# Transformer layer: rotary attention and gated channel-mix feed-forward over 32 sequences

A Trainium2 kernel in raw Bass, and a series of changes to it. Each change is traced through the code, then its result is given.

The kernel runs one transformer layer over 32 sequences as a software pipeline. `steps` unrolls the steps below 2 and from 28 on, and runs those between in a loop of two steps per trip; in step b the engines work on sequences from b-2 to b+3. SP loads inputs, stores the rotated q and k parts to the DRAM tensor `scratch`, and reloads them as stacked high and low rows into the double-buffered `q_st` and `k_st`. PE computes row-maximum scores, transposed scores, value products and dense products into two-bank PSUM tensors; ACT evaluates Exp, Tanh and copies, while DVE and Pool take maxima, normalisation, rotation and residuals. Semaphores order all of it, most of them counted per sequence through `Seq.count`.

## The inputs

The reference program's inputs, by name, type and shape:

~~~text
L0_attn_x: float32 [32, 512, 256]
L0_attn_Wq: float32 [256, 256]
L0_attn_Wk: float32 [256, 256]
L0_attn_Wv: float32 [256, 256]
L0_attn_Wu: float32 [256, 256]
L0_attn_bu: float32 [256]
L0_ffn_W_r: float32 [256, 256]
L0_ffn_W_k: float32 [256, 256]
L0_ffn_W_v: float32 [256, 256]
L0_ffn_mu_r: float32 [256]
L0_ffn_mu_k: float32 [256]
~~~

## The kernel

This version passes the check below. Parts that the changes do not touch are left out, as marked.

~~~python
from contextlib import ExitStack
import concourse.bass as bass
from concourse import mybir
ALU = mybir.AluOpType
ACT = mybir.ActivationFunctionType
AX = mybir.AxisListType
F32 = mybir.dt.float32
F32R = mybir.dt.float32r
BF16 = mybir.dt.bfloat16
P = 128
B, T, C = 32, 512, 256
H, D = 16, 16
HALF = D // 2
CB = C // P
TC = T // P
GH = 4
NG = H // GH
UNITS = NG * TC
SCORES = UNITS * GH
LEAD = 7
COPIES = 3
SROWS = COPIES * D
MROWS = 2
PAIRS = H // 2
VW = D + 1
SLOTS = 2
EPS = 1e-5
FIRST, LAST = -3, B + 1
LOOP_FROM, LOOP_PAIRS = 2, 13
CONSTS = 7
LOOP_TO = LOOP_FROM + 2 * LOOP_PAIRS
class Seq:
    def __init__(self, add, i=None):
        self.add, self.i = add, i
    def plus(self, d):
        return Seq(self.add + d, self.i)
    def active(self):
        return self.i is not None or 0 <= self.add < B
    def index(self, eng):
        return self.add if self.i is None else eng.snap(self.i * 2 + self.add)
    def has(self, per, n):
        return self.i is not None or per * self.add + n > 0
    def count(self, per, n):
        if self.i is None:
            return min(max(per * self.add + n, 0), per * B)
        assert per * self.add + n > 0
        return self.i * (2 * per) + (per * self.add + n)
def layer_kernel(nc, x, wq, wk, wv, wu, bu, w_r, w_k, w_v, mu_r, mu_k, cos_t, sin_t, out):
    scratch = nc.dram_tensor("parts_scratch", [2, 2, 2 * D, H * T], F32)
    with ExitStack() as ctx:
        def sb(name, shape, dt=F32):
            return ctx.enter_context(nc.sbuf_tensor(name, shape, dt))
        def sem(name):
            return ctx.enter_context(nc.semaphore(name))
        ident = sb("ident", [P, P])
        WEIGHTS = ("q", "k", "v", "u", "r", "fk", "fv")
# ... lines 57 to 98 left out
        f_hi = sb("f_hi", [P, CB, T], F32R)
        f_lo = sb("f_lo", [P, CB, T], F32R)
        gate = sb("gate", [P, TC, C])
        st_ps = ctx.enter_context(nc.psum_tensor("st_ps", [P, 2, T], F32))
        s_ps = ctx.enter_context(nc.psum_tensor("s_ps", [P, 2, T], F32))
        pv_ps = ctx.enter_context(nc.psum_tensor("pv_ps", [P, 2, T], F32))
        d_ps = ctx.enter_context(nc.psum_tensor("d_ps", [P, 2, T], F32))
        w_qk_in, w_in, c_in, ident_ok, const_ok = sem("w_qk_in"), sem("w_in"), sem("c_in"), sem("ident_ok"), sem("const_ok")
        wT_ready, w_hi_done, wT_done = sem("wT_ready"), sem("w_hi_done"), sem("wT_done")
        x_in, xres_in, parts_out, stack_in = sem("x_in"), sem("xres_in"), sem("parts_out"), sem("stack_in")
        mrow_in, attn_in, out_stored = sem("mrow_in"), sem("attn_in"), sem("out_stored")
        st_ready, s_ready, pv_done = sem("st_ready"), sem("s_ready"), sem("pv_done")
        xT_ready, qk_ready, v_ready = sem("xT_ready"), sem("qk_ready"), sem("v_ready")
        mt_ready, wu_ready, yT_ready = sem("mt_ready"), sem("wu_ready"), sem("yT_ready")
        k_ready, r_ready, o_ready = sem("k_ready"), sem("r_ready"), sem("o_ready")
        exp_done, xn_done, xnT_done = sem("exp_done"), sem("xn_done"), sem("xnT_done")
        v_done, hi_done = sem("v_done"), sem("hi_done")
        yn_done, ynT_done = sem("yn_done"), sem("ynT_done")
        xnT_split = sem("xnT_split")
# ... lines 118 to 131 left out
        JOBS = [("O", -2, 1, gated, 2, 2), ("V", 1, 0, v_done, 2, 1), ("M", 0, 1, msplit, 8, 4),
# ... lines 133 to 141 left out
        NUMBER = {(name, n): k for k, (name, _, n, *_) in enumerate(JOBS)}
        BANK = {job: k % 2 for job, k in NUMBER.items()}
        DENSE = ["O1", "V0", "V1", "XT", "WU0", "WU1", "Q0", "Q1", "YT", "K0", "K1", "FK0", "FK1", "R0", "R1", "O0"]
        MAX_T = {1: (0, 1), 5: (0, 2), 9: (0, 3), 13: (1, 0)}
# ... lines 146 to 156 left out
        def weight_bank(w):
            return (d_ps, st_ps, s_ps, pv_ps)[w // 2][:, w % 2, :]
        def steps(eng, body, first=FIRST):
            for b in range(first, LOOP_FROM):
                body(Seq(b), b % 2)
            with eng.Fori(0, LOOP_PAIRS) as i:
                for par in range(2):
                    body(Seq(LOOP_FROM + par, i), par)
            for b in range(LOOP_TO, LAST + 1):
                body(Seq(b), b % 2)
        def first(s):
            return s.i is None and s.add == 0
        def head_at(p):
            return PAIRS * (p % 2) + p // 2
        def row_max_at(b, u, j):
            n = GH * (u + LEAD) + j
            return (b, n) if n < SCORES else (b.plus(1), n - SCORES)
        def max_place(n):
            pair, half, qc = n // 8, n % 2, n % 8 // 2
            return half, pair, qc
        block = ctx.enter_context(nc.Block())
        @block.sync
        def _(sp):
            sp.dma_start(xn[:, :, :], x[0].rearrange("(c p) d -> p c d", p=P)).then_inc(x_in, 16)
            for w, src in enumerate((wq, wk, wv, wu, w_r, w_k, w_v)):
                dst, src = probs[:, w // GH, w % GH, :], src.rearrange("(o p) c -> p o c", p=P)
                if WEIGHTS[w] != "u":
                    sp.dma_start(dst.rearrange("p (o c) -> p o c", o=CB), src).then_inc(w_qk_in if w < 2 else w_in, 16)
                    continue
                for e in range(2):
                    for o in range(CB):
                        sp.dma_start(dst.rearrange("p (o i e c) -> p o i e c", o=CB, i=CB, e=2)[:, :, o, e, :],
                                     src.rearrange("p o (e i c) -> p o e i c", e=2, i=CB)[:, :, e, o, :]).then_inc(w_in, 16)
            sp.dma_start(cos_sb[:, :], cos_t).then_inc(c_in, 16)
            sp.dma_start(sin_sb[:, :], sin_t).then_inc(c_in, 16)
            sp.dma_start(bu_sb[:, :], bu.rearrange("(a c) -> a c", a=1).to_broadcast([P, C])).then_inc(c_in, 16)
            for n, mu in enumerate((mu_r, mu_k)):
                for o in range(CB):
                    sp.dma_start(mu_sb[:, n, o:o + 1],
                                 mu[o * P:(o + 1) * P].rearrange("(p a) -> p a", a=1)).then_inc(c_in, 16)
            def carry_wait(b):
                if b.i is not None:
                    sp.sem_inc(sp_passed, 1)
            def step(b, par):
                def store_out():
                    s = b.plus(-2)
                    if s.active():
                        n = s.index(sp)
                        sp.wait_ge(out_done, s.count(2, 2))
                        carry_wait(b)
                        sp.dma_start(out[n].rearrange("(c p) d -> p c d", p=P),
                                     gate[:, :, :]).then_inc(out_stored, 16)
                def load_stacks(go):
                    s = b.plus(1)
                    if not s.active():
                        return
                    if go == 0:
                        sp.wait_ge(parts_out, s.count(32, 32))
                        carry_wait(b)
                        if b.plus(-1).has(SCORES, SCORES):
                            sp.wait_ge(st_ready, b.plus(-1).count(SCORES, SCORES))
                    n = 1 - par
                    for half in range(2):
                        row, cols = 64 * half, slice(half * PAIRS * T, (half + 1) * PAIRS * T)
                        src_q, src_k = scratch[n, 0][:, cols], scratch[n, 1][:, cols]
                        twice = bass.AP(src_q.tensor, src_q.offset, [[H * T, D], [0, 2], [1, PAIRS * T]])
                        both = bass.AP(src_k.tensor, src_k.offset, [[H * T, D], [D * H * T, 2], [1, PAIRS * T]])
                        if go == 0:
                            pieces = ((q_st[n], row, 2 * D, twice), (k_st[n], row, 2 * D, both))
                        else:
                            pieces = ((q_st[n], row + 2 * D, D, src_q[D:2 * D]), (k_st[n], row + 2 * D, D, src_k[0:D]))
                        for dst, at, count, src in pieces:
                            sp.dma_start(dst[at:at + count, :, :].bitcast(F32).rearrange("p h t -> p (h t)"),
                                         src).then_inc(stack_in, 16)
                def move_attn(s, g):
                    if not s.active():
                        return
                    sp.wait_ge(attn_done, s.count(4, g + 1))
                    carry_wait(b)
                    if g == 0:
                        if s.plus(-1).has(2, 2):
                            sp.wait_ge(wu_ready, s.plus(-1).count(2, 2))
                    for j in range(GH):
                        row = P * (g // 2) + 64 * (j % 2) + D * (2 * (g % 2) + j // 2)
                        sp.dma_start(attnT[row % P:row % P + D, row // P, :],
                                     attn[32 * j:32 * j + D, :]).then_inc(attn_in, 16)
                def move_max(s, g):
                    if not s.active():
                        return
                    sp.wait_ge(msplit, s.count(8, 2 * g + 2))
                    dst = q_st[(s.add) % 2]
                    for half in range(2):
                        for m in range(MROWS):
                            row = 64 * half + SROWS + m
                            sp.dma_start(dst[row:row + 1, 2 * g:2 * g + 2, :].bitcast(F32)
                                         .rearrange("p h (c t) -> p (h c) t", c=TC),
                                         mparts[half * 2 * TC:(half + 1) * 2 * TC, m, :].bitcast(F32)).then_inc(mrow_in, 16)
                def load_residual():
                    if b.active():
                        n = b.index(sp)
                        if b.plus(-2).has(2, 2):
                            sp.wait_ge(out_done, b.plus(-2).count(2, 2))
                        carry_wait(b)
                        sp.dma_start(y[par][:, :, :], x[n].rearrange("(c p) d -> p c d", p=P)).then_inc(xres_in, 16)
                def load_x():
                    s = b.plus(3)
                    if s.active():
                        n = s.index(sp)
                        sp.wait_ge(xT_ready, b.plus(2).count(2, 2))
                        carry_wait(b)
                        sp.dma_start(xn[:, :, :], x[n].rearrange("(c p) d -> p c d", p=P)).then_inc(x_in, 16)
                def store_parts(s, half, t):
                    if s.active():
                        sp.wait_ge(sub2, s.count(2, t + 1))
                        carry_wait(b)
                        if s.plus(-2).has(128, 128):
                            sp.wait_ge(stack_in, s.plus(-2).count(128, 128))
                        sp.dma_start(scratch[half, t].rearrange("(k r i) (h c) -> (i h) (k r) c", k=2, r=2, h=H),
                                     parts[:, t, :, :, :].bitcast(F32).rearrange("p k r c -> p (k r) c")).then_inc(parts_out, 16)
                move_attn(b.plus(-1), 3)
                move_max(b, 1)
                store_out()
                store_parts(b.plus(1), 1 - par, 1)
                load_stacks(0)
                load_x()
                load_residual()
                move_max(b, 2)
                load_stacks(1)
                move_attn(b, 0)
                move_max(b, 3)
                move_attn(b, 1)
                move_max(b.plus(1), 0)
                move_attn(b, 2)
                store_parts(b.plus(2), par, 0)
            steps(sp, step, FIRST + 1)
            sp.wait_ge(out_stored, 16 * B)
        @block.gpsimd
        def _(pool):
            nc.gpsimd.memset(ident[:, :], 0.0).then_inc(ident_ok, 1)
# ... lines 296 to 298 left out
            pool.wait_ge(ident_ok, 2)
            nc.gpsimd.memset(mhalf[:, :], -0.5).then_inc(const_ok, 1)
            pool.wait_ge(const_ok, 1)
            def step(b, par):
                def finish():
                    s = b.plus(-2)
                    if s.active():
                        for n in range(2):
                            pool.wait_ge(gated, s.count(2, n + 1))
                            t = gate[:, 2 * n:2 * n + 2, :]
                            nc.gpsimd.tensor_tensor(t, t, y[par][:, 2 * n:2 * n + 2, :], ALU.add).then_inc(out_done, 1)
                def add_bu():
                    s = b.plus(-1)
                    if s.active():
                        pool.wait_ge(xres_in, s.count(16, 16))
                        nc.gpsimd.tensor_tensor(y[1 - par][:, :, :], y[1 - par][:, :, :],
                                                bu_sb[:, :].rearrange("p (a c) -> p a c", a=1)
                                                .to_broadcast([P, TC, C]), ALU.add).then_inc(bu_added, 1)
                def rope_mults(t, r):
                    s = b.plus(2)
                    if s.active() and not first(s):
                        k = 6 * t + 2 * r
                        pool.wait_ge(qk_done, s.count(4, 2 * t + r + 1))
                        if r == 0:
                            if s.plus(-1).has(32, 32):
                                pool.wait_ge(parts_out, s.plus(-1).count(32, 32))
                            nc.gpsimd.tensor_tensor(rot[:, t, 1, :], rope_t[:, 0, :], sin_sb[:, :],
                                                    ALU.mult).then_inc(rope_step, 1)
# ... lines 327 to 335 left out
                def rope_sums(t):
                    s = b.plus(2)
                    if s.active() and not first(s):
                        pool.wait_ge(rope_step, s.count(12, 6 * t + 3))
                        nc.gpsimd.tensor_tensor(rot[:, t, 1, :], rot[:, t, 1, :], rope_t[:, 0, :],
                                                ALU.add).then_inc(rope_step, 1)
                        pool.wait_ge(rope_step, s.count(12, 6 * t + 4))
                        nc.gpsimd.tensor_tensor(rot[:, t, 0, :], rot[:, t, 0, :], rope_t[:, 1, :],
                                                ALU.subtract).then_inc(rope_step, 1)
                def low_parts(t):
                    s = b.plus(2)
                    if s.active() and not first(s):
                        pool.wait_ge(hi_done, s.count(2, t + 1))
                        nc.gpsimd.tensor_tensor(parts[:, t, 1, :, :], rot[:, t, :, :], parts[:, t, 0, :, :],
                                                ALU.subtract).then_inc(sub2, 1)
                def difference(o):
                    s = b.plus(-1)
                    if s.active():
                        pool.wait_ge(ynT_done, s.count(2, o + 1))
                        if s.plus(-1).has(2, o + 1):
                            pool.wait_ge(r_lo_done, s.plus(-1).count(2, o + 1))
                        nc.gpsimd.tensor_tensor(xrT[:, o, :], ynT[:, o, 1:T + 1], ynT[:, o, 0:T],
                                                ALU.subtract).then_inc(diff_done, 1)
                def low_r(o):
                    s = b.plus(-1)
                    if s.active():
                        pool.wait_ge(r_hi_done, s.count(2, o + 1))
                        nc.gpsimd.tensor_tensor(r_lo[:, o, :], xrT[:, o, :], r_hi[:, o, :],
                                                ALU.subtract).then_inc(r_lo_done, 1)
                def low_a(o):
                    s = b.plus(-1)
                    if s.active():
                        pool.wait_ge(a_hi_done, s.count(2, o + 1))
                        nc.gpsimd.tensor_tensor(f_lo[:, o, :], attnT[:, o, :], f_hi[:, o, :],
                                                ALU.subtract).then_inc(a_lo_done, 1)
                def low_f(k, o):
                    s = b.plus(-1)
                    if s.active():
                        pool.wait_ge(f_hi_done, s.count(4, 2 * k + o + 1))
                        nc.gpsimd.tensor_tensor(f_lo[:, o, :], mixT[:, o, :], f_hi[:, o, :],
                                                ALU.subtract).then_inc(f_lo_done, 1)
                def scales(s, n, stat, scale, ve, mean, rs, nm):
                    if s.active():
                        a, z = 2 * n, 2 * n + 2
                        pool.wait_ge(stat, s.count(6, 3 * n + 3))
                        nc.gpsimd.tensor_tensor(rs[:, a:z], ve[:, a:z], mhalf[:, :], ALU.pow).then_inc(scale, 1)
                        pool.wait_ge(scale, s.count(4, 2 * n + 1))
                        nc.gpsimd.tensor_tensor(nm[:, a:z], mean[:, a:z], rs[:, a:z], ALU.mult).then_inc(scale, 1)
                def square(o):
                    s = b.plus(-1)
                    if s.active():
                        pool.wait_ge(relu_done, s.count(2, o + 1))
                        nc.gpsimd.tensor_tensor(mixT[:, o, :], mixT[:, o, :], mixT[:, o, :], ALU.mult).then_inc(ksq_done, 1)
# ... lines 389 to 415 left out
            for n in range(2):
                pool.wait_ge(const_ok, 3 * n + 1)
                nc.gpsimd.memset(v_ext[n][:, :, :], 1.0).then_inc(const_ok, 1)
                for half in range(2):
                    pool.wait_ge(const_ok, 3 * n + 2 + half)
                    nc.gpsimd.memset(k_st[n][64 * half + 32:64 * half + 64, :, :].bitcast(F32), 1.0).then_inc(const_ok, 1)
            pool.wait_ge(const_ok, 7)
            nc.gpsimd.memset(ynT[:, :, 0:1], 0.0).then_inc(const_ok, 1)
            pool.wait_ge(const_ok, 8)
            pool.wait_ge(c_in, 16 * CONSTS)
            steps(pool, step, FIRST + 1)
        @block.scalar
        def _(act):
            def step(b, par):
                def v_evac(n):
                    s = b.plus(1)
                    if s.active():
                        act.wait_ge(v_ready, s.count(2, n + 1))
                        if b.plus(-1).has(UNITS, UNITS):
                            act.wait_ge(pv_done, b.plus(-1).count(UNITS, UNITS))
                        nc.scalar.activation(
                            v_ext[1 - par][:, 2 * n:2 * n + 2, 0:H * VW].rearrange("p c (h d) -> p c h d", h=H)[:, :, :, 0:D],
                            d_ps[:, BANK["V", n], :].rearrange("p (c h d) -> p c h d", c=2, h=H), ACT.Copy).then_inc(v_done, 1)
                def xT_evac(n):
                    s = b.plus(2)
                    if s.active():
                        act.wait_ge(xT_ready, s.count(2, n + 1))
                        if s.plus(-1).has(2, 2):
                            act.wait_ge(v_ready, s.plus(-1).count(2, 2))
                        nc.scalar.activation(xnT_hi[:, n, :], d_ps[:, BANK["XT", n], :], ACT.Copy).then_inc(xnT_done, 1)
                def yT_evac(n):
                    s = b.plus(-1)
                    if s.active():
                        act.wait_ge(yT_ready, s.count(2, n + 1))
                        if s.plus(-1).has(4, 4):
                            act.wait_ge(shift_done, s.plus(-1).count(4, 4))
                        if b.has(NG, 1):
                            act.wait_ge(attn_done, b.count(NG, 1))
                        nc.scalar.activation(ynT[:, n, 1:T + 1], d_ps[:, BANK["YT", n], :], ACT.Copy).then_inc(ynT_done, 1)
                def norm1(c):
                    s = b.plus(2)
                    if s.active():
                        act.wait_ge(ln1_scale, s.count(4, 2 * (c // 2) + 2))
                        nc.scalar.activation(xn[:, c, :], xn[:, c, :], ACT.Identity, scale=rs1[:, c:c + 1],
                                             bias=nm1[:, c:c + 1]).then_inc(xn_done, 1)
                def norm2(n):
                    s = b.plus(-1)
                    if s.active():
                        act.wait_ge(ln2_scale, s.count(4, 2 * n + 2))
                        if s.plus(-1).has(4, 4):
                            act.wait_ge(f_lo_done, s.plus(-1).count(4, 4))
                        for c in (2 * n, 2 * n + 1):
                            nc.scalar.activation(yn[:, c, :], y[1 - par][:, c, :], ACT.Identity, scale=rs2[:, c:c + 1],
                                                 bias=nm2[:, c:c + 1]).then_inc(yn_done, 1)
                def qk_evac(t, r):
                    s = b.plus(2)
                    if s.active():
                        act.wait_ge(qk_ready, s.count(4, 2 * t + r + 1))
                        if s.has(12, 6 * t):
                            act.wait_ge(rope_step, s.count(12, 6 * t))
                        nc.scalar.activation(rope_t[:, r, :], d_ps[:, BANK["QK"[t], r], :],
                                             ACT.Copy).then_inc(qk_done, 1)
                def high(t):
                    s = b.plus(2)
                    if s.active():
                        act.wait_ge(rope_step, s.count(12, 6 * t + 6))
                        nc.scalar.activation(parts[:, t, 0, :, :], rot[:, t, :, :], ACT.Copy).then_inc(hi_done, 1)
                def relu(n):
                    s = b.plus(-1)
                    if s.active():
                        act.wait_ge(k_ready, s.count(2, n + 1))
                        act.wait_ge(f_lo_done, s.count(4, n + 1))
                        nc.scalar.activation(mixT[:, n, :], d_ps[:, BANK["FK", n], :], ACT.Relu).then_inc(relu_done, 1)
                def high_r(o):
                    s = b.plus(-1)
                    if s.active():
                        act.wait_ge(shift_done, s.count(4, 3 + o))
                        if s.plus(-1).has(2, 2):
                            act.wait_ge(r_ready, s.plus(-1).count(2, 2))
                        nc.scalar.activation(r_hi[:, o, :], xrT[:, o, :], ACT.Copy).then_inc(r_hi_done, 1)
                def high_a(o):
                    s = b.plus(-1)
                    if s.active():
                        act.wait_ge(attn_in, s.count(64 * NG, 64 * 2 * (o + 1)))
                        if s.plus(-1).has(2, 2):
                            act.wait_ge(o_ready, s.plus(-1).count(2, 2))
                        nc.scalar.activation(f_hi[:, o, :], attnT[:, o, :], ACT.Copy).then_inc(a_hi_done, 1)
                def high_f(k, o):
                    s = b.plus(-1)
                    if not s.active():
                        return
                    if k == 0:
                        act.wait_ge(shift_done, s.count(4, 1 + o))
                        act.wait_ge(wu_ready, s.count(2, 2))
                    else:
                        act.wait_ge(ksq_done, s.count(2, o + 1))
                        act.wait_ge(k_ready, s.count(2, 2))
                    nc.scalar.activation(f_hi[:, o, :], mixT[:, o, :], ACT.Copy).then_inc(f_hi_done, 1)
                def tanh(n):
                    s = b.plus(-1)
                    if s.active():
                        act.wait_ge(r_ready, s.count(2, n + 1))
                        if s.has(16, 0):
                            act.wait_ge(out_stored, s.count(16, 0))
                        nc.scalar.activation(gate[:, 2 * n:2 * n + 2, :].rearrange("p c d -> p (c d)"),
                                             d_ps[:, BANK["R", n], :], ACT.Tanh, scale=0.5).then_inc(tanh_done, 1)
# ... lines 522 to 524 left out
                          (3, 1): [(high_a, 1)], (3, 2): [(xT_evac, 0)], (3, 3): [(xT_evac, 1)],
                          (6, 0): [(norm2, 0)], (6, 3): [(qk_evac, 0, 0)],
                          (7, 2): [(norm2, 1)], (7, 3): [(qk_evac, 0, 1)], (8, 2): [(yT_evac, 0)],
                          (8, 3): [(yT_evac, 1)], (9, 3): [(qk_evac, 1, 0)], (10, 0): [(high_f, 0, 0)],
                          (10, 1): [(high_f, 0, 1)], (11, 1): [(high, 0)], (10, 3): [(qk_evac, 1, 1)],
                          (11, 0): [(high_r, 0)], (11, 3): [(relu, 0)], (12, 0): [(high_r, 1)],
                          (12, 3): [(relu, 1)], (13, 1): [(high_f, 1, 0)], (13, 3): [(tanh, 0)],
                          (14, 0): [(high_f, 1, 1)], (14, 3): [(tanh, 1)],
                          (15, 2): [(high, 1)]}
                for u in range(UNITS):
                    for j in range(GH):
                        if b.active():
                            n = GH * u + j
                            act.wait_ge(st_ready, b.count(SCORES, n + 1))
                            if j == 0:
                                if b.has(UNITS, u - SLOTS + 1):
                                    act.wait_ge(pv_done, b.count(UNITS, u - SLOTS + 1))
                            nc.scalar.activation(probs[:, u % SLOTS, j, :], st_ps[:, n % 2, :], ACT.Exp,
                                                 scale=float(D) ** -0.5).then_inc(exp_done, 1)
# ... lines 544 to 547 left out
        def _(dve):
            def turned_weight(w, name):
# ... lines 550 to 552 left out
                def places(tile):
                    for o in range(CB):
                        for i in range(CB):
                            if name in ("q", "k"):
                                yield (src[:, o, i, :].rearrange("p (h i r) -> p r i h", i=HALF, r=2),
                                       tile[:, i, :].rearrange("p (r i h) -> p r i h", r=2, h=H)[:, :, :, o * 8:o * 8 + 8])
                            else:
                                yield src[:, o, i, :], tile[:, i, o * P:(o + 1) * P]
                for block, dst in places(w_hi[name]):
                    nc.vector.tensor_scalar(dst, block, scale, None, ALU.mult).then_inc(w_hi_done, 1)
                dve.wait_ge(w_hi_done, 4 * w + 4)
                for (block, dst), (_, high) in zip(places(w_lo[name]), places(w_hi[name])):
# ... lines 565 to 567 left out
                ins.then_inc(wT_done, 1)
            def step(b, par):
                def row_max(u, qc):
                    s, n = row_max_at(b, u, qc)
                    if s.active():
                        half, pair, chunk = max_place(n)
                        col = GH * TC * (pair // 2) + 2 * TC * half + TC * (pair % 2) + chunk
                        dve.wait_ge(s_ready, s.count(SCORES, n + 1))
                        nc.vector.tensor_reduce(mx[:, col:col + 1], s_ps[:, n % 2, :], AX.X, ALU.max).then_inc(max_done, 1)
                def split_max(s, g, half):
# ... lines 578 to 580 left out
                    if half == 0:
                        dve.wait_ge(mt_ready, s.count(4, g + 1))
                        if s.has(64 * NG, 64 * g):
                            dve.wait_ge(mrow_in, s.count(64 * NG, 64 * g))
                        nc.vector.tensor_scalar(mparts[:, 0, :], m, -1.0, None, ALU.mult).then_inc(msplit, 1)
                    else:
                        dve.wait_ge(msplit, s.count(8, 2 * g + 1))
# ... lines 588 to 639 left out
                def stats1_of(n, stage):
                    s = b.plus(3)
                    if s.active():
                        if stage == 0:
                            dve.wait_ge(x_in, s.count(16, 16))
                        layer_stats(s, n, stage, ln1_stat, xn, stats1, mv1, ve1, mean1, xn_done)
                def stats2_of(n, stage):
                    s = b.plus(-1)
                    if s.active():
                        if stage == 0:
                            dve.wait_ge(res_done, s.count(2, n + 1))
                        layer_stats(s, n, stage, ln2_stat, y[1 - par], stats2, mv2, ve2, mean2, yn_done)
                def split_xnT(n):
                    s = b.plus(2)
                    if s.active():
                        dve.wait_ge(xnT_done, s.count(2, n + 1))
                        nc.vector.tensor_tensor(xnT_lo[:, n, :], d_ps[:, BANK["XT", n], :], xnT_hi[:, n, :],
                                                ALU.subtract).then_inc(xnT_split, 1)
# ... lines 658 to 668 left out
                def gate_v(s, n):
                    if s.active():
                        dve.wait_ge(o_ready, s.count(2, n + 1))
                        dve.wait_ge(tanh_done, s.count(2, n + 1))
                        t = gate[:, 2 * n:2 * n + 2, :].rearrange("p c d -> p (c d)")
                        nc.vector.scalar_tensor_tensor(out=t, in0=t, scalar=1.0, in1=d_ps[:, BANK["O", n], :],
                                                       op0=ALU.add, op1=ALU.mult).then_inc(gated, 1)
                def first_rope(t):
# ... lines 677 to 686 left out
                    nc.vector.tensor_tensor(rope_t[:, 1, :], rope_t[:, 1, :], sin_sb[:, :], ALU.mult).then_inc(rope_step, 1)
                    nc.vector.tensor_tensor(rot[:, t, 1, :], rot[:, t, 1, :], rope_t[:, 0, :], ALU.add).then_inc(rope_step, 1)
                    dve.wait_ge(rope_step, k + 4)
                    nc.vector.tensor_tensor(rot[:, t, 0, :], rot[:, t, 0, :], rope_t[:, 1, :],
                                            ALU.subtract).then_inc(rope_step, 1)
                def first_low(t):
                    if not first(b.plus(2)):
                        return
                    dve.wait_ge(hi_done, t + 1)
                    nc.vector.tensor_tensor(parts[:, t, 1, :, :], rot[:, t, :, :], parts[:, t, 0, :, :],
                                            ALU.subtract).then_inc(sub2, 1)
# ... lines 698 to 732 left out
            for w in range(4, 7):
                turned_weight(w, WEIGHTS[w])
            steps(dve, step, FIRST + 2)
        @block.tensor
        def _(pe):
            pe.wait_ge(ident_ok, 2)
            pe.wait_ge(w_qk_in, 16 * 2)
            for w in range(7):
                if w == 2:
                    pe.wait_ge(w_in, 16 * 8)
                src = probs[:, w // GH, w % GH, :].rearrange("p (o c) -> p o c", o=CB)
                for o in range(CB):
                    for i in range(CB):
                        ins = nc.tensor.transpose(weight_bank(w)[:, (o * CB + i) * P:(o * CB + i + 1) * P],
                                                  src[:, o, i * P:(i + 1) * P], ident[:, :])
                ins.then_inc(wT_ready, 1)
            pe.wait_ge(wT_done, 2)
            def step(b, par):
                def score_T(u, j):
                    if not b.active():
                        return
                    g, c = divmod(u, TC)
                    n, p = GH * u + j, GH * g + j
                    row, slot = 64 * (p % 2), p // 2
                    if c == 0 and j == 0:
                        pe.wait_ge(mrow_in, b.count(64 * NG, 64 * (g + 1)))
                    if b.has(SCORES, n - 1):
                        pe.wait_ge(exp_done, b.count(SCORES, n - 1))
                    nc.tensor.matmul(st_ps[:, n % 2, :],
                                     k_st[par][row:row + SROWS + MROWS, slot, c * P:(c + 1) * P],
                                     q_st[par][row:row + SROWS + MROWS, slot, :], start=True, stop=True).then_inc(st_ready, 1)
                def score(u, j):
                    s, n = row_max_at(b, u, j)
                    if not s.active():
                        return
                    half, slot, qc = max_place(n)
                    row, at = 64 * half, s.add % 2
                    if n == 0:
                        pe.wait_ge(stack_in, s.count(128, 128))
                        if first(s):
                            pe.wait_ge(wT_done, 7)
                    if s.has(SCORES, n - 1):
                        pe.wait_ge(max_done, s.count(SCORES, n - 1))
                    nc.tensor.matmul(s_ps[:, n % 2, :], q_st[at][row:row + SROWS, slot, qc * P:(qc + 1) * P],
                                     k_st[at][row:row + SROWS, slot, :], start=True, stop=True).then_inc(s_ready, 1)
                def values(s, half, u):
                    if not s.active():
                        return
                    g, c = divmod(u, TC)
                    pe.wait_ge(exp_done, s.count(SCORES, GH * (u + 1)))
                    if u == 0:
                        pe.wait_ge(v_done, s.count(2, 2))
                    if c == 0 and s.has(3 * NG, 3 * g - 5):
                        pe.wait_ge(norm_step, s.count(3 * NG, 3 * g - 5))
                    for j in range(GH):
                        h = head_at(GH * g + j)
                        ins = nc.tensor.matmul(pv_ps[32 * j:32 * j + 32, g % 2, :], v_ext[half][:, c, VW * h:VW * h + 32],
                                               probs[:, u % SLOTS, j, :], start=(c == 0), stop=(c == TC - 1))
                    ins.then_inc(pv_done, 1)
                def open_bank(name, n):
                    free = bank_reader(b, NUMBER[name, n])
                    if free is not None:
                        pe.wait_ge(free[0], free[1])
                    return d_ps[:, BANK[name, n], :]
                def row_max_T(s, g):
                    if not s.active():
                        return
                    pe.wait_ge(max_done, s.count(SCORES, GH * TC * (g + 1)))
                    w = GH * TC
                    bank = open_bank("M", g)
                    nc.tensor.transpose(bank[0:w, 0:P], mx[:, g * w:(g + 1) * w], ident[:, :]).then_inc(mt_ready, 1)
                def turn(s, name, n, src, src_done, done):
                    if not s.active():
                        return
                    bank = open_bank(name, n)
                    pe.wait_ge(src_done, s.count(4, 4))
                    for c in range(TC):
                        ins = nc.tensor.transpose(bank[:, c * P:(c + 1) * P], src[:, c, n * P:(n + 1) * P], ident[:, :])
                    ins.then_inc(done, 1)
                def products(bank, w, x, first, last):
                    for k, (a, z) in enumerate(((0, 0), (0, 1), (1, 0))):
                        ins = nc.tensor.matmul(bank, w[a], x[z], start=first and k == 0, stop=last and k == 2)
                    return ins
                def channel_rows(s, name, n, i, w, src, src_done, per, k, done):
                    if not s.active():
                        return
                    bank = open_bank(name, n) if i == 0 else d_ps[:, BANK[name, n], :]
                    if i == 0:
                        pe.wait_ge(src_done, s.count(per, k))
                    ins = products(bank, [t[:, i, n * P:(n + 1) * P] for t in w], [t[:, i, :] for t in src],
                                   i == 0, i == CB - 1)
                    if i == CB - 1:
                        ins.then_inc(done, 1)
                def token_rows(s, name, n, m, w, src, src_done, per, k, done):
                    if not s.active():
                        return
                    bank = open_bank(name, n) if m == 0 else d_ps[:, BANK[name, n], :]
                    if m == 0:
                        pe.wait_ge(src_done, s.count(per, k))
                    c = 2 * n + m
                    for i in range(CB):
# ... lines 834 to 838 left out
                def weight(name):
                    return w_hi[name], w_lo[name]
                def dense(u, half):
                    name = DENSE[u]
                    prev = b.plus(-1)
                    if name == "XT":
                        turn(b.plus(2), "XT", half, xn, xn_done, xT_ready)
                    elif name == "YT":
                        turn(prev, "YT", half, yn, yn_done, yT_ready)
                    elif name[:-1] in ("Q", "K"):
                        channel_rows(b.plus(2), name[0], int(name[1]), half,
                                     weight(name[0].lower()), (xnT_hi, xnT_lo), xnT_split, 2, 2, qk_ready)
                    elif name[:-1] == "FK":
                        channel_rows(prev, "FK", int(name[-1]), half, weight("fk"), (f_hi, f_lo), f_lo_done, 4, 2, k_ready)
                    elif name[:-1] == "V":
                        token_rows(b.plus(1), "V", int(name[-1]), half, weight("v"), (xnT_hi, xnT_lo),
                                   xnT_split, 2, 2, v_ready)
                    elif name[:-1] == "WU":
                        token_rows(prev, "WU", int(name[-1]), half, weight("u"), (f_hi, f_lo), a_lo_done, 2, 2, wu_ready)
                    elif name[:-1] == "R":
                        token_rows(prev, "R", int(name[-1]), half, weight("r"), (r_hi, r_lo), r_lo_done, 2, 2, r_ready)
                    elif name[:-1] == "O":
                        token_rows(b.plus(-2) if name == "O1" else prev, "O", int(name[-1]), half, weight("fv"), (f_hi, f_lo), f_lo_done, 4, 4, o_ready)
                for u in range(UNITS):
                    for j in range(GH):
                        score_T(u, j)
                        score(u, j)
                        if j in (1, 2):
                            dense(u, j - 1)
                    if u == 0:
                        values(b.plus(-1), 1 - par, UNITS - 1)
                    else:
                        values(b, par, u - 1)
                    if u in MAX_T:
                        d, g = MAX_T[u]
                        row_max_T(b.plus(d), g)
            for b in range(FIRST, -1):
                step(Seq(b), b % 2)
            pe.wait_ge(wT_done, 4)
            pe.wait_ge(const_ok, 8)
            steps(pe, step, -1)
_INS = ["L0_attn_x", "L0_attn_Wq", "L0_attn_Wk", "L0_attn_Wv", "L0_attn_Wu", "L0_attn_bu",
        "L0_ffn_W_r", "L0_ffn_W_k", "L0_ffn_W_v", "L0_ffn_mu_r", "L0_ffn_mu_k"]
def kernel(**inputs):
# ... lines 883 to 892 left out
    for name, a in [(n, inputs[n]) for n in _INS] + list(tables.items()):
        a = np.ascontiguousarray(a)
        arrays[f"in_{name}_dram"] = a
        args.append(nc.dram_tensor(f"in_{name}_dram", a.shape, mybir.dt.from_np(a.dtype), kind="ExternalInput").ap())
    args.append(nc.dram_tensor("out_0_dram", (B, T, C), F32, kind="ExternalOutput").ap())
# ... lines 898 to 901 left out
~~~

## The check

Each version is built for the chip and then run in the instruction-level simulator with its race detector on. The run must end, and the outputs must be finite and agree with the reference within bounds. A version can fail by a data race (a PSUM bank conflict among them), a semaphore race, a deadlock, NaN or inf, wrong values, a read of memory that it has not written, or a refusal by the build. The simulator fills memory that was never written with NaN and refuses most reads of bytes that still belong to an earlier tile.

## Change 1, to the kernel above

~~~diff
--- before.py
+++ after.py
@@ -167,26 +167,21 @@
         def first(s):
             return s.i is None and s.add == 0
         def head_at(p):
-            return PAIRS * (p % 2) + p // 2
+            slot = p // 2
+            return 8 * (slot // 4) + 4 * (p % 2) + slot % 4
         def row_max_at(b, u, j):
             n = GH * (u + LEAD) + j
             return (b, n) if n < SCORES else (b.plus(1), n - SCORES)
         def max_place(n):
-            pair, half, qc = n // 8, n % 2, n % 8 // 2
+            pair, half, qc = n // 8, 1 - n % 2, n % 8 // 2
             return half, pair, qc
         block = ctx.enter_context(nc.Block())
         @block.sync
         def _(sp):
             sp.dma_start(xn[:, :, :], x[0].rearrange("(c p) d -> p c d", p=P)).then_inc(x_in, 16)
             for w, src in enumerate((wq, wk, wv, wu, w_r, w_k, w_v)):
-                dst, src = probs[:, w // GH, w % GH, :], src.rearrange("(o p) c -> p o c", p=P)
-                if WEIGHTS[w] != "u":
-                    sp.dma_start(dst.rearrange("p (o c) -> p o c", o=CB), src).then_inc(w_qk_in if w < 2 else w_in, 16)
-                    continue
-                for e in range(2):
-                    for o in range(CB):
-                        sp.dma_start(dst.rearrange("p (o i e c) -> p o i e c", o=CB, i=CB, e=2)[:, :, o, e, :],
-                                     src.rearrange("p o (e i c) -> p o e i c", e=2, i=CB)[:, :, e, o, :]).then_inc(w_in, 16)
+                sp.dma_start(probs[:, w // GH, w % GH, :].rearrange("p (o c) -> p o c", o=CB),
+                             src.rearrange("(o p) c -> p o c", p=P)).then_inc(w_qk_in if w < 2 else w_in, 16)
             sp.dma_start(cos_sb[:, :], cos_t).then_inc(c_in, 16)
             sp.dma_start(sin_sb[:, :], sin_t).then_inc(c_in, 16)
             sp.dma_start(bu_sb[:, :], bu.rearrange("(a c) -> a c", a=1).to_broadcast([P, C])).then_inc(c_in, 16)
@@ -217,16 +212,17 @@
                             sp.wait_ge(st_ready, b.plus(-1).count(SCORES, SCORES))
                     n = 1 - par
                     for half in range(2):
-                        row, cols = 64 * half, slice(half * PAIRS * T, (half + 1) * PAIRS * T)
-                        src_q, src_k = scratch[n, 0][:, cols], scratch[n, 1][:, cols]
-                        twice = bass.AP(src_q.tensor, src_q.offset, [[H * T, D], [0, 2], [1, PAIRS * T]])
-                        both = bass.AP(src_k.tensor, src_k.offset, [[H * T, D], [D * H * T, 2], [1, PAIRS * T]])
+                        row = 64 * half
+                        src_q, src_k = (scratch[n, t].rearrange("r (a e c) -> r a e c", a=2, e=2)[:, :, half, :] for t in range(2))
+                        high_q = src_q[0:D]
+                        twice = bass.AP(high_q.tensor, high_q.offset, [[0, 2]] + [list(a) for a in high_q.ap])
                         if go == 0:
-                            pieces = ((q_st[n], row, 2 * D, twice), (k_st[n], row, 2 * D, both))
+                            pieces = ((q_st[n], row, 2 * D, twice), (k_st[n], row, 2 * D, src_k[0:2 * D]))
                         else:
-                            pieces = ((q_st[n], row + 2 * D, D, src_q[D:2 * D]), (k_st[n], row + 2 * D, D, src_k[0:D]))
+                            pieces = ((q_st[n], row + 2 * D, D, src_q[D:2 * D]),
+                                      (k_st[n], row + 2 * D, D, src_k[0:D]))
                         for dst, at, count, src in pieces:
-                            sp.dma_start(dst[at:at + count, :, :].bitcast(F32).rearrange("p h t -> p (h t)"),
+                            sp.dma_start(dst[at:at + count, :, :].bitcast(F32).rearrange("p (a h) t -> p a (h t)", a=2),
                                          src).then_inc(stack_in, 16)
                 def move_attn(s, g):
                     if not s.active():
@@ -237,7 +233,7 @@
                         if s.plus(-1).has(2, 2):
                             sp.wait_ge(wu_ready, s.plus(-1).count(2, 2))
                     for j in range(GH):
-                        row = P * (g // 2) + 64 * (j % 2) + D * (2 * (g % 2) + j // 2)
+                        row = head_at(g * GH + j) * D
                         sp.dma_start(attnT[row % P:row % P + D, row // P, :],
                                      attn[32 * j:32 * j + D, :]).then_inc(attn_in, 16)
                 def move_max(s, g):
@@ -739,7 +735,7 @@
             pe.wait_ge(w_qk_in, 16 * 2)
             for w in range(7):
                 if w == 2:
-                    pe.wait_ge(w_in, 16 * 8)
+                    pe.wait_ge(w_in, 16 * 5)
                 src = probs[:, w // GH, w % GH, :].rearrange("p (o c) -> p o c", o=CB)
                 for o in range(CB):
                     for i in range(CB):
~~~

The change renumbers heads in `head_at`, loads `wu` unpermuted, stacks the high and low rows in blocks instead of interleaved, and swaps the half order in `max_place`. Two things are to be checked: whether `q_st` and `k_st` pair the same head and the intended parts row by row, and whether each `attnT` block holds the heads that `high_a`'s `attn_in` count covers and `wu` expects.

`load_stacks` views the columns as `(a e c)` with a = 2 and e = 2, so c is four heads and each half takes heads 8a + 4·half + 0..3. The view `p (a h) t` puts them in slot 4a + h, so slot p // 2 of half p % 2 holds the head that `head_at` returns, and `values` uses the same index. `store_parts` puts high parts in rows 0–15 of `scratch` and low parts in 16–31. `twice` gives q high in rows 0–31, against k high then k low; rows 32–47 pair q low with k high. `score` and `row_max` share `max_place`, so its swap stays consistent.

For p = 4g + j, `head_at(g * GH + j) * D` equals 128·(g // 2) + 64·(j % 2) + 16·(2·(g % 2) + j // 2). Groups 0 and 1 fill block 0 with heads 0–7. Each group adds 64 to `attn_in`, so `high_a(0)` at 128 has its whole block and `high_a(1)` at 256 has block 1. Rows are in natural head order, matching unpermuted `wu`, and `w_in` gets the five transfers that PE awaits.

Verdict: it passes the check.

Result: the version passed the check.

## Change 2, on top of change 1

~~~diff
--- before.py
+++ after.py
@@ -167,8 +167,7 @@
         def first(s):
             return s.i is None and s.add == 0
         def head_at(p):
-            slot = p // 2
-            return 8 * (slot // 4) + 4 * (p % 2) + slot % 4
+            return p // 2 + PAIRS * (p % 2)
         def row_max_at(b, u, j):
             n = GH * (u + LEAD) + j
             return (b, n) if n < SCORES else (b.plus(1), n - SCORES)
@@ -212,17 +211,16 @@
                             sp.wait_ge(st_ready, b.plus(-1).count(SCORES, SCORES))
                     n = 1 - par
                     for half in range(2):
-                        row = 64 * half
-                        src_q, src_k = (scratch[n, t].rearrange("r (a e c) -> r a e c", a=2, e=2)[:, :, half, :] for t in range(2))
-                        high_q = src_q[0:D]
+                        row, cols = 64 * half, slice(half * PAIRS * T, (half + 1) * PAIRS * T)
+                        high_q = scratch[n, 0][0:D, cols]
                         twice = bass.AP(high_q.tensor, high_q.offset, [[0, 2]] + [list(a) for a in high_q.ap])
                         if go == 0:
-                            pieces = ((q_st[n], row, 2 * D, twice), (k_st[n], row, 2 * D, src_k[0:2 * D]))
+                            pieces = ((q_st[n], row, 2 * D, twice), (k_st[n], row, 2 * D, scratch[n, 1][0:2 * D, cols]))
                         else:
-                            pieces = ((q_st[n], row + 2 * D, D, src_q[D:2 * D]),
-                                      (k_st[n], row + 2 * D, D, src_k[0:D]))
+                            pieces = ((q_st[n], row + 2 * D, D, scratch[n, 0][D:2 * D, cols]),
+                                      (k_st[n], row + 2 * D, D, scratch[n, 1][0:D, cols]))
                         for dst, at, count, src in pieces:
-                            sp.dma_start(dst[at:at + count, :, :].bitcast(F32).rearrange("p (a h) t -> p a (h t)", a=2),
+                            sp.dma_start(dst[at:at + count, :, :].bitcast(F32).rearrange("p h t -> p (h t)"),
                                          src).then_inc(stack_in, 16)
                 def move_attn(s, g):
                     if not s.active():
~~~

The change sets `head_at` to `p // 2 + PAIRS * (p % 2)` and loads each half of `q_st` and `k_st` from one contiguous column range of `scratch`. Two things are to be checked: whether the heads stacked in each half agree with the `head_at` index used in `values`, and whether the `attn_in` count in `high_a` covers every row of the `attnT` block it reads.

`cols` is one contiguous range of eight heads, so half 0 stacks heads 0–7 and half 1 heads 8–15, with slot p // 2 holding head p // 2 + 8·(p % 2). `score_T` reads row `64 * (p % 2)` and slot `p // 2`, and `values` takes `head_at(p)`, the same head. Scores and values agree.

`move_attn` writes row `head_at(g * GH + j) * D`. Group 0 now gives heads 0, 8, 1, 9, that is rows 0, 128, 16, 144: two pieces in each `attnT` block. Groups 0 and 1 together deliver heads 0–3 and 8–11. Heads 4–7, which are rows 64–127 of block 0, come from groups 2 and 3.

Each group adds 4 × 16 = 64 to `attn_in`, and `high_a(0)` waits only for 128 within a sequence, which stands for groups 0 and 1. The first piece of group 2, p = 8, writes partitions 64–79 of block 0 and takes the count to 144. `high_a(0)` copies all 128 partitions of `attnT[:, 0, :]` with that write unordered against it. In the version it starts from, groups 0 and 1 filled block 0.

Verdict: it fails with a data race.

Result: the version failed with a data race.

~~~text
RaceCondition: Single-core race (core 0)
READ(attnT) without proper synchronization with prior op WRITE(attnT) that updates attn_in to 144, but this READ only waited on attn_in >= 128. The prior op is SDMA packets on HWDGE queue of SP (qSPDynamicHW) engines 0,1,2,3,4,5,6,7,8,9,10,11,12,13,14,15 (#67 on engine 0).
Prior Instruction I-136 :  SP DMACopy wait:S[attn_done]>=3 out=[dt.float32@attnT_set+65536:[[1024, 16], [1, 512]]] in=[dt.float32@attn_set:[[512, 16], [1, 512]]] queue=qSPDynamicHW mode=Copy oob_is_err=True cce_op=AluOpType.bypass single_packet=False ant_dge_precooked=False  update:S[attn_in]+=16
Current Instruction I-1698 : ACT Activation wait:S[attn_in]>=128 out=[dt.float32r@f_hi_set:[[1024, 128], [1, 512]]] in=[dt.float32@attnT_set:[[1024, 128], [1, 512]], 0, 1, 0] func=ActivationFunctionType.Copy  update:S[a_hi_done]++1
~~~

## Change 3, to the kernel above

~~~diff
--- before.py
+++ after.py
@@ -105,7 +105,7 @@
         d_ps = ctx.enter_context(nc.psum_tensor("d_ps", [P, 2, T], F32))
         w_qk_in, w_in, c_in, ident_ok, const_ok = sem("w_qk_in"), sem("w_in"), sem("c_in"), sem("ident_ok"), sem("const_ok")
         wT_ready, w_hi_done, wT_done = sem("wT_ready"), sem("w_hi_done"), sem("wT_done")
-        x_in, xres_in, parts_out, stack_in = sem("x_in"), sem("xres_in"), sem("parts_out"), sem("stack_in")
+        x_in, xres_in, parts_out, stack_in, stack2_in = sem("x_in"), sem("xres_in"), sem("parts_out"), sem("stack_in"), sem("stack2_in")
         mrow_in, attn_in, out_stored = sem("mrow_in"), sem("attn_in"), sem("out_stored")
         st_ready, s_ready, pv_done = sem("st_ready"), sem("s_ready"), sem("pv_done")
         xT_ready, qk_ready, v_ready = sem("xT_ready"), sem("qk_ready"), sem("v_ready")
@@ -172,7 +172,7 @@
             n = GH * (u + LEAD) + j
             return (b, n) if n < SCORES else (b.plus(1), n - SCORES)
         def max_place(n):
-            pair, half, qc = n // 8, n % 2, n % 8 // 2
+            pair, half, qc = n // 8, 1 - n % 2, n % 8 // 2
             return half, pair, qc
         block = ctx.enter_context(nc.Block())
         @block.sync
@@ -210,24 +210,24 @@
                     s = b.plus(1)
                     if not s.active():
                         return
+                    if b.i is None and b.add <= 0:
+                        sp.wait_ge(const_ok, 7)
                     if go == 0:
                         sp.wait_ge(parts_out, s.count(32, 32))
                         carry_wait(b)
                         if b.plus(-1).has(SCORES, SCORES):
                             sp.wait_ge(st_ready, b.plus(-1).count(SCORES, SCORES))
-                    n = 1 - par
+                    n, slots = 1 - par, slice(go * PAIRS // 2, (go + 1) * PAIRS // 2)
                     for half in range(2):
-                        row, cols = 64 * half, slice(half * PAIRS * T, (half + 1) * PAIRS * T)
-                        src_q, src_k = scratch[n, 0][:, cols], scratch[n, 1][:, cols]
-                        twice = bass.AP(src_q.tensor, src_q.offset, [[H * T, D], [0, 2], [1, PAIRS * T]])
-                        both = bass.AP(src_k.tensor, src_k.offset, [[H * T, D], [D * H * T, 2], [1, PAIRS * T]])
-                        if go == 0:
-                            pieces = ((q_st[n], row, 2 * D, twice), (k_st[n], row, 2 * D, both))
-                        else:
-                            pieces = ((q_st[n], row + 2 * D, D, src_q[D:2 * D]), (k_st[n], row + 2 * D, D, src_k[0:D]))
-                        for dst, at, count, src in pieces:
-                            sp.dma_start(dst[at:at + count, :, :].bitcast(F32).rearrange("p h t -> p (h t)"),
-                                         src).then_inc(stack_in, 16)
+                        row, at = 64 * half, (2 * half + go) * PAIRS // 2 * T
+                        src_q, src_k = [scratch[n, t][:, at:at + PAIRS // 2 * T] for t in range(2)]
+                        twice = bass.AP(src_q.tensor, src_q.offset, [[H * T, D], [0, 2], [1, PAIRS // 2 * T]])
+                        both = bass.AP(src_k.tensor, src_k.offset, [[H * T, D], [D * H * T, 2], [1, PAIRS // 2 * T]])
+                        for dst, at, count, src in ((q_st[n], row, 2 * D, twice), (k_st[n], row, 2 * D, both),
+                                                    (q_st[n], row + 2 * D, D, src_q[D:2 * D]),
+                                                    (k_st[n], row + 2 * D, D, src_k[0:D])):
+                            sp.dma_start(dst[at:at + count, slots, :].bitcast(F32).rearrange("p h t -> p (h t)"),
+                                         src).then_inc((stack_in, stack2_in)[go], 16)
                 def move_attn(s, g):
                     if not s.active():
                         return
@@ -271,6 +271,7 @@
                         carry_wait(b)
                         if s.plus(-2).has(128, 128):
                             sp.wait_ge(stack_in, s.plus(-2).count(128, 128))
+                            sp.wait_ge(stack2_in, s.plus(-2).count(128, 128))
                         sp.dma_start(scratch[half, t].rearrange("(k r i) (h c) -> (i h) (k r) c", k=2, r=2, h=H),
                                      parts[:, t, :, :, :].bitcast(F32).rearrange("p k r c -> p (k r) c")).then_inc(parts_out, 16)
                 move_attn(b.plus(-1), 3)
@@ -278,11 +279,11 @@
                 store_out()
                 store_parts(b.plus(1), 1 - par, 1)
                 load_stacks(0)
-                load_x()
-                load_residual()
                 move_max(b, 2)
                 load_stacks(1)
+                load_x()
                 move_attn(b, 0)
+                load_residual()
                 move_max(b, 3)
                 move_attn(b, 1)
                 move_max(b.plus(1), 0)
@@ -771,6 +772,8 @@
                         pe.wait_ge(stack_in, s.count(128, 128))
                         if first(s):
                             pe.wait_ge(wT_done, 7)
+                    if n == SCORES // 2:
+                        pe.wait_ge(stack2_in, s.count(128, 128))
                     if s.has(SCORES, n - 1):
                         pe.wait_ge(max_done, s.count(SCORES, n - 1))
                     nc.tensor.matmul(s_ps[:, n % 2, :], q_st[at][row:row + SROWS, slot, qc * P:(qc + 1) * P],
@@ -863,8 +866,9 @@
                     for j in range(GH):
                         score_T(u, j)
                         score(u, j)
-                        if j in (1, 2):
-                            dense(u, j - 1)
+                        if j == 1:
+                            dense(u, 0)
+                            dense(u, 1)
                     if u == 0:
                         values(b.plus(-1), 1 - par, UNITS - 1)
                     else:
~~~

The change splits the stack loads by slot range, counts the second range on `stack2_in`, adds a `const_ok` wait, and reorders some loads, the `max_place` halves and the `dense` calls. Two things are to be checked: whether `score` reads upper slots only after the `stack2_in` wait at `SCORES // 2`, and whether `wait_ge(const_ok, 7)` places Pool's `k_st` memsets before every early stack load.

`load_stacks(0)` fills slots 0–3 of both halves and `load_stacks(1)` slots 4–7, eight transfers each, so each semaphore gains 128 per sequence. `max_place` takes the slot as n // 8: `score` reads slots 4–7 from n = 32 on, and the `stack2_in` wait stands at n == 32, in unit 1 of step s. `score_T` reaches slot 4 at g = 2, unit 8 of that step, later in PE's stream. The second loads of sequence s+1 stand behind `move_max(s, 2)`, whose `msplit` needs PE's unit 5 transpose of step s, so they cannot fill the earlier count. Upper slots are read after their loads.

Both calls now write `k_st` rows 32–47 and 96–111, inside Pool's memsets. `const_ok` is 1 after `mhalf`, 2 after `v_ext[0]`, 3 and 4 after `k_st[0]`, 5 after `v_ext[1]`, 6 and 7 after `k_st[1]`, each memset waiting for the previous count. The guard is true at b = -1 and b = 0, the first loads of `k_st[0]` and `k_st[1]`. Every later load is issued behind those waits on SP.

Verdict: it passes the check.

Result: the version passed the check.

## Change 4, on top of change 3

~~~diff
--- before.py
+++ after.py
@@ -271,7 +271,6 @@
                         carry_wait(b)
                         if s.plus(-2).has(128, 128):
                             sp.wait_ge(stack_in, s.plus(-2).count(128, 128))
-                            sp.wait_ge(stack2_in, s.plus(-2).count(128, 128))
                         sp.dma_start(scratch[half, t].rearrange("(k r i) (h c) -> (i h) (k r) c", k=2, r=2, h=H),
                                      parts[:, t, :, :, :].bitcast(F32).rearrange("p k r c -> p (k r) c")).then_inc(parts_out, 16)
                 move_attn(b.plus(-1), 3)
~~~

The change removes the `stack2_in` wait from `store_parts`, leaving its `stack_in` wait in place. Two things are to be checked: whether every `load_stacks(1)` read of `scratch` has completed before either `store_parts` call overwrites that half, and whether the sync queue's other waits, such as the `msplit` wait in `move_max`, order those transfers in the unrolled steps as well as in the loop.

For sequence r, `load_stacks(1)` reads `scratch` in SP step r-1. The same half is overwritten by sequence r+2: `store_parts(b.plus(2), par, 0)` ends step r, and `store_parts(b.plus(1), 1 - par, 1)` comes in step r+1. PE waits for `stack2_in` at 128(r+1) when `score` reaches n = 32, which is unit 1 of step r. `row_max_T` for group 2 follows at the end of unit 5 and raises `mt_ready` to 4r+3. DVE's `split_max` waits for that count before it adds to `msplit`, and `move_max(b, 2)` in SP step r waits for `msplit` 8r+6. Hence the reads had completed when SP passed that wait, ahead of both stores.

The SP sequencer does the waiting before it dispatches a DMA (the Trainium skill, "DMA: Bandwidth & Descriptors"), so the passed wait also holds for the stores. `steps` calls one body for unrolled and looped steps. The first overwrite is sequence 2, in step 0, where `move_max(b, 2)` is active; the last is sequence 31, in steps 29 and 30. Every r from 0 to 29 has its `msplit` wait.

Verdict: it passes the check.

Result: the version passed the check.

## Change 5, to the kernel above

This one passes the check and is taken as given; later changes start from it.

~~~diff
--- before.py
+++ after.py
@@ -172,7 +172,7 @@
             n = GH * (u + LEAD) + j
             return (b, n) if n < SCORES else (b.plus(1), n - SCORES)
         def max_place(n):
-            pair, half, qc = n // 8, n % 2, n % 8 // 2
+            pair, half, qc = n // 8, 1 - n % 2, n % 8 // 2
             return half, pair, qc
         block = ctx.enter_context(nc.Block())
         @block.sync
@@ -210,6 +210,8 @@
                     s = b.plus(1)
                     if not s.active():
                         return
+                    if b.i is None and b.add <= 0:
+                        sp.wait_ge(const_ok, 7)
                     if go == 0:
                         sp.wait_ge(parts_out, s.count(32, 32))
                         carry_wait(b)
@@ -278,11 +280,11 @@
                 store_out()
                 store_parts(b.plus(1), 1 - par, 1)
                 load_stacks(0)
-                load_x()
-                load_residual()
                 move_max(b, 2)
                 load_stacks(1)
+                load_x()
                 move_attn(b, 0)
+                load_residual()
                 move_max(b, 3)
                 move_attn(b, 1)
                 move_max(b.plus(1), 0)
@@ -863,8 +865,9 @@
                     for j in range(GH):
                         score_T(u, j)
                         score(u, j)
-                        if j in (1, 2):
-                            dense(u, j - 1)
+                        if j == 1:
+                            dense(u, 0)
+                            dense(u, 1)
                     if u == 0:
                         values(b.plus(-1), 1 - par, UNITS - 1)
                     else:
~~~

## Change 6, on top of change 5

~~~diff
--- before.py
+++ after.py
@@ -210,8 +210,6 @@
                     s = b.plus(1)
                     if not s.active():
                         return
-                    if b.i is None and b.add <= 0:
-                        sp.wait_ge(const_ok, 7)
                     if go == 0:
                         sp.wait_ge(parts_out, s.count(32, 32))
                         carry_wait(b)
@@ -280,11 +278,11 @@
                 store_out()
                 store_parts(b.plus(1), 1 - par, 1)
                 load_stacks(0)
+                load_x()
+                load_residual()
                 move_max(b, 2)
                 load_stacks(1)
-                load_x()
                 move_attn(b, 0)
-                load_residual()
                 move_max(b, 3)
                 move_attn(b, 1)
                 move_max(b.plus(1), 0)
~~~

The change removes the `const_ok` wait from `load_stacks` and returns `load_x` and `load_residual` to their places between `load_stacks(0)` and `move_max(b, 2)`. Two things are to be checked: whether the rows of `k_st` that `load_stacks(0)` writes are disjoint from those Pool memsets, and whether every `load_stacks(1)` write to `k_st` is ordered after Pool's `memset` of the same rows.

`load_stacks(0)` writes `2 * D` rows of `k_st[n]` from `row`: 0–31 and 64–95. Pool's memsets cover `64 * half + 32` up to `64 * half + 64`: 32–63 and 96–127. The two sets share no row, so these transfers need no order against the memsets.

`load_stacks(1)` writes rows 32–47 and 96–111, inside the memsets, first in SP step -1. In front of it `load_x` again handles sequence 2 and waits for `xT_ready` at `b.plus(2).count(2, 2)` = 4. Counts 3 and 4 come from the XT transposes of sequence 1 in PE step -1, and PE passes `pe.wait_ge(const_ok, 8)` before that step. Pool reaches 8 only after `k_st[0]` at 3 and 4 and `k_st[1]` at 6 and 7, each memset waiting for the previous count. The `load_stacks(1)` loads of step -1, and those of `k_st[1]` in step 0 further along the SP queue, therefore follow all four memsets.

That wait closes no circle: XT is unit 3 of PE step -1, while `score` first waits for `stack_in` in unit 9.

Verdict: it passes the check.

Result: the version passed the check.
